# A change to a kernel

A Trainium2 kernel in raw Bass. Each change is traced through the code before it is run; then its result is given, and at the end why.

## The inputs

From the reference program:

~~~python
kernel_name = 'mk_recurrent_d1_jaxref_r8_e9e358'
_drawn_inputs = setup_inputs
def setup_inputs(seed: int=0):
    np.random.seed(seed)
    _w = jnp.asarray
    def _L0_attn_setup():
        import jax, jax.numpy as jnp
        import numpy as np
        D_MODEL = 128
        NUM_HEADS = 16
        HEAD_DIM = D_MODEL // NUM_HEADS
        WINDOW = 128
        SCALE = HEAD_DIM ** (-0.5)
        key = jax.random.key(seed)
        ks = jax.random.split(key, 5)
        B, S = (2, 256)
        x = jax.random.normal(ks[0], (B, S, D_MODEL), dtype=jnp.float32)
        init = lambda k: jax.random.normal(k, (D_MODEL, D_MODEL), dtype=jnp.float32) * D_MODEL ** (-0.5)
        return {'x': x, 'Wq': init(ks[1]), 'Wk': init(ks[2]), 'Wv': init(ks[3]), 'Wo': init(ks[4])}
    _L0_attn_in = _L0_attn_setup()
    def _L0_ffn_setup():
        import jax, jax.numpy as jnp
        import numpy as np
        E, D, F = (8, 128, 512)
        B, S = (4, 256)
        def _layernorm(x, g, b, eps=1e-05):
            mu = jnp.mean(x, axis=-1, keepdims=True)
            var = jnp.var(x, axis=-1, keepdims=True)
            return (x - mu) * jax.lax.rsqrt(var + eps) * g + b
        key = jax.random.key(seed)
        ks = jax.random.split(key, 5)
        return {'input_features': jax.random.normal(ks[0], (B, S, D), jnp.float32), 'centroids': jax.random.normal(ks[1], (E, D), jnp.float32) * 0.1, 'ln_g': jnp.ones((E, D), jnp.float32), 'ln_b': jnp.zeros((E, D), jnp.float32), 'w1': jax.random.normal(ks[2], (E, F, D), jnp.float32) * (1.0 / np.sqrt(D).astype(np.float32)), 'b1': jnp.zeros((E, F), jnp.float32), 'w2': jax.random.normal(ks[3], (E, D, F), jnp.float32) * (1.0 / np.sqrt(F).astype(np.float32)), 'b2': jnp.zeros((E, D), jnp.float32)}
    _L0_ffn_in = _L0_ffn_setup()
    _d = {'L0_attn_x': _L0_attn_in['x'], 'L0_attn_Wq': _L0_attn_in['Wq'], 'L0_attn_Wk': _L0_attn_in['Wk'], 'L0_attn_Wv': _L0_attn_in['Wv'], 'L0_attn_Wo': _L0_attn_in['Wo'], 'L0_ffn_centroids': _L0_ffn_in['centroids'], 'L0_ffn_ln_g': _L0_ffn_in['ln_g'], 'L0_ffn_ln_b': _L0_ffn_in['ln_b'], 'L0_ffn_w1': _L0_ffn_in['w1'], 'L0_ffn_b1': _L0_ffn_in['b1'], 'L0_ffn_w2': _L0_ffn_in['w2'], 'L0_ffn_b2': _L0_ffn_in['b2']}
    _x0 = _d['L0_attn_x']
    _d['L0_attn_x'] = jax.random.normal(jax.random.fold_in(jax.random.key(seed), 1), (4, 512, 128), dtype=_x0.dtype)
    del _x0
    return _d
def setup_inputs(seed=0):
    import zlib
    import numpy as np
    out = dict(_drawn_inputs(seed))
    spreads = {'L0_ffn_ln_g': (1.0, 0.6),
     'L0_ffn_ln_b': (0.0, 0.8),
     'L0_ffn_b1': (0.0, 0.8),
     'L0_ffn_b2': (0.0, 0.8)}
    factors = {}
    for name, (base, spread) in spreads.items():
        noise = np.random.default_rng([zlib.crc32(name.encode()), seed]).standard_normal(out[name].shape)
        drawn = base * np.exp(spread * noise) if base else spread * noise
        out[name] = jnp.asarray(drawn.astype(out[name].dtype))
    for name, factor in factors.items():
        out[name] = (out[name] * factor).astype(out[name].dtype)
    return out
~~~

## The kernel

This version passes the check below. Parts that the changes do not touch are left out, as marked.

~~~python
from contextlib import ExitStack
import concourse.bass as bass
from concourse import mybir
ALU = mybir.AluOpType
ACT = mybir.ActivationFunctionType
AX = mybir.AxisListType
F32 = mybir.dt.float32
F32R = mybir.dt.float32r
BF16 = mybir.dt.bfloat16
I32 = mybir.dt.int32
U32 = mybir.dt.uint32
P = 128
def build(nc, x, w_attn, small, w_ffn, b2, ident_in, out):
    T, D = x.shape
    B = 4
    S = T // B
    NT = T // P
    QT = S // P
    DH = 8
    H = D // DH
    G = H // 4
    SCALE = DH ** -0.5
    E = b2.shape[0]
    F = 512
    FC = F // P
    EPS = 1e-5
    NS = (T - E) // P + E
    NX = NS + 2
    ROW = D + 1
    UNITS = B * G
    STEPS = UNITS * QT
    LAG = 2
    QRING = 6
    RING = 3
    VW = DH + 1
    BASE0 = QT * 2
    FFN_AT = STEPS // 2
    W1W, B1W, W2W = F, FC, FC * D
    O_B1, O_W2, O_B2 = W1W, W1W + B1W, W1W + B1W + W2W
    WW = O_B2 + D
    ST1 = W1W + B1W
    ST2 = W2W + D
    def q_tiles(kt):
        return max(0, kt - 1), min(QT, kt + 2)
    tasks = []
    for t in range(-1, STEPS + 8):
        u, kt = divmod(t, QT)
        g, b = u % G, u // G
        if t == -1:
            tasks += [(t, "max_t", 0), (t, "max_t", 1)]
            continue
# ... lines 52 to 60 stand in the diff
            tasks.append((t, "q_proj", b + 1))
        if kt == 3 and g == 0 and b + 1 < B:
# ... lines 63 to 69 left out
    TURNS = (NS + 3) // 4
    assert TURNS == 6 and len({t for t, _, _ in tasks if t >= 0}) == len(tasks) - 2
    number = {(kind, arg): m for m, (_, kind, arg) in enumerate(tasks)}
    END = max(t for t, _, _ in tasks) + 1
    def tasks_at(t):
        return [(kind, arg) for at, kind, arg in tasks if at == t]
    with ExitStack() as ctx:
        def sb(name, shape, dt=F32):
            return ctx.enter_context(nc.sbuf_tensor(name, shape, dt)).ap()
        def sem(name):
            return ctx.enter_context(nc.semaphore(name))
        ident = sb("ident", [P, P])
        before = sb("before", [P, P], BF16)
        ones_b = sb("ones_b", [P, P], BF16)
        xn = sb("xn", [P, NT, D])
# ... lines 85 to 92 stand in the diff
        qhl = sb("qhl", [P, 2, S], F32R)
        khl = sb("khl", [P, 2, S], F32R)
        qst = sb("qst", [P, QRING, 4, S], F32R)
        kst = sb("kst", [P, 2, G, S], F32R)
        mneg = sb("mneg", [P, 2, 4 * QT])
        mT = sb("mT", [4 * QT, 2, P], F32R)
        probs = sb("probs", [P, RING, 4, 3 * P])
        oT = sb("oT", [P, 2, S])
# ... lines 101 to 104 left out
        gtmp = sb("gtmp", [P, 2, QT * D])
        stats = sb("stats", [P, NT, 6])
        mv = sb("mv", [P, NT, 2])
        vare = sb("vare", [P, NT])
        rstd = sb("rstd", [P, NT])
# ... lines 110 to 115 left out
        stage1, stage2, hid = [], [], []
        for par in range(2):
            stage1.append(pool_ws[:, o:o + ST1])
            o += ST1
        for par in range(2):
            stage2.append(pool_ws[:, o:o + ST2])
            o += ST2
        for par in range(2):
            hid.append(pool_ws[:, o:o + F])
            o += F
        zT = sb("zT", [P, NS * P])
        s_of = [s0] + [zT[:, S * (b - 1):S * b].rearrange("p (c d) -> p c d", d=D) for b in range(1, B)]
# ... lines 128 to 130 left out
        aff = sb("aff", [P, NT, E])
# ... lines 132 to 134 left out
        firstw = sb("firstw", [P, E])
# ... lines 136 to 143 left out
        npad = sb("npad", [P, E])
        ends = sb("ends", [P, E])
# ... lines 146 to 153 stand in the diff
        z_dram = nc.dram_tensor("z_dram", (NS * P, ROW), F32, kind="Internal").ap()
        f_dram = nc.dram_tensor("f_dram", (T + NS * P, D), F32, kind="Internal").ap()
        x_in = [sem(f"x_in{b}") for b in range(B)]
# ... lines 157 to 159 left out
        w_in = sem("w_in")
        consts_set = sem("consts_set")
        vp_set = sem("vp_set")
        qst_zero = sem("qst_zero")
        kst_ones = sem("kst_ones")
        var_done = sem("var_done")
        rstd_done = sem("rstd_done")
# ... lines 167 to 173 left out
        hi_done = sem("hi_done")
        lo_done = sem("lo_done")
        q_placed = [sem(f"q_placed{r}") for r in range(QRING // 2)]
        k_placed = [sem(f"k_placed{r}") for r in range(2)]
        s_full = sem("s_full")
        s_max = sem("s_max")
# ... lines 180 to 182 left out
        exp_done = sem("exp_done")
        p_masked = sem("p_masked")
        pv_done = sem("pv_done")
        pv_copied = sem("pv_copied")
        misc_full = sem("misc_full")
        misc_empty = sem("misc_empty")
# ... lines 189 to 196 left out
        route = sem("route")
        rowtot_done = sem("rowtot_done")
        slots_done = sem("slots_done")
        experts_done = sem("experts_done")
# ... lines 201 to 206 left out
        zs_in = sem("zs_in")
        dest_copied = sem("dest_copied")
# ... lines 209 to 216 stand in the diff
        sending = sem("sending")
        h_full = sem("h_full")
# ... lines 219 to 221 left out
        y_copied = sem("y_copied")
        y_sent = [sem(f"y_sent{r}") for r in range(2)]
        f_in = [sem(f"f_in{b}") for b in range(B)]
        x_again = [sem(f"x_again{b}") for b in range(B)]
        gate_in = sem("gate_in")
        gate_exp = sem("gate_exp")
        gate_plus = sem("gate_plus")
# ... lines 229 to 240 stand in the diff
            o = (tile * H + h) * VW
            return vp[:, o:o + 32]
        def s_width(qt):
            lo, hi = q_tiles(qt)
# ... lines 245 to 250 left out
        def _(sp):
            def load_x(b):
                sp.dma_start(xn[:, QT * b:QT * (b + 1), :], x_tok[:, QT * b:QT * (b + 1), :]).then_inc(x_in[b], 16)
            load_x(0)
            sp.dma_start(ident[:], ident_in).then_inc(ident_in_s, 16)
            sp.dma_start(wqk, w_attn).then_inc(proj_in, 16)
# ... lines 257 to 293 stand in the diff
                if u % 2 == 0 and u + 4 < UNITS:
                    place_q(u // 2 + 2)
# ... lines 296 to 299 left out
                if u == 4:
                    sp.wait_ge(z_sent, 16 * NT)
                    sp.dma_start(zs, z_dram.rearrange("(j p) r -> p j r", p=P)).then_inc(zs_in, 16)
                if u == FFN_AT // QT - 1:
                    sp.wait_ge(y_sent[0], 16 * ((NS + 1) // 2))
                    sp.wait_ge(y_sent[1], 16 * (NS // 2))
                    for c in range(B):
# ... lines 307 to 313 stand in the diff
        def _(pe):
            def turn_x(b):
                pe.wait_ge(xn_done, b + 1)
                for c in range(QT):
                    mm = nc.tensor.transpose(ps[:, b, P * c:P * (c + 1)], xn[:, QT * b + c, :], ident[:])
# ... lines 319 to 330 left out
            def maxima_item(n):
                u, rest = divmod(n, 2 * QT)
                qt, jj = divmod(rest, 2)
                b, g, r = u // G, u % G, u % QRING
                lo, hi = q_tiles(qt)
                if rest == 0:
                    pair, nr = u // 2, QRING // 2
                    pe.wait_ge(q_placed[pair % nr], 16 * 12 * (pair // nr + 1))
                    pe.wait_ge(k_placed[b % 2], 16 * 3 * (b // 2 + 1))
                if n >= 2:
                    pe.wait_ge(s_max, n - 1)
                for i in range(2):
                    mm = nc.tensor.matmul(ps[:, SM + 2 * (n % 2) + i, 0:P * (hi - lo)],
                                          qst[0:96, r, 2 * jj + i, P * qt:P * (qt + 1)],
                                          kst[0:96, b % 2, g, P * lo:P * hi], start=True, stop=True)
                mm.then_inc(s_full, 1)
            def score(t, j):
                u, kt = divmod(t, QT)
# ... lines 349 to 361 stand in the diff
                b, g = u // G, u % G
                lo, hi = q_tiles(kt)
                pe.wait_ge(p_masked, t + 1)
                if kt == 0 and u >= 1:
                    pe.wait_ge(pv_copied, u)
# ... lines 367 to 371 left out
            def task(kind, arg):
                m = number[kind, arg]
                if m >= 1:
                    pe.wait_ge(misc_empty, m)
                dst = bank(MISC)
                if kind == "max_t":
                    pe.wait_ge(s_max, 2 * QT * (arg + 1))
# ... lines 379 to 399 stand in the diff
                    mm = project(dst, 1, arg)
                elif kind == "o_turn":
                    pe.wait_ge(pv_copied, arg + 1)
                    for qt in range(QT):
                        mm = nc.tensor.transpose(dst[:, P * qt:P * (qt + 1)], oT[:, arg % 2, P * qt:P * (qt + 1)],
                                                 ident[:])
                elif kind == "on_turn":
                    pe.wait_ge(o_normed, G * (arg + 1))
                    for qt in range(QT):
                        mm = nc.tensor.transpose(dst[:, P * qt:P * (qt + 1)], on[:, qt, :], ident[:])
                elif kind == "wo":
                    pe.wait_ge(on_turned, arg + 1)
                    for qt in range(QT):
                        mm = nc.tensor.matmul(dst[:, P * qt:P * (qt + 1)], onT[:, P * qt:P * (qt + 1)], wqk[:, 3, :],
# ... lines 414 to 419 stand in the diff
                    pe.wait_ge(h_act, j - 1)
                for c in range(FC):
                    mm = nc.tensor.matmul(ps[:, 2 * par + c // 2, P * (c % 2):P * (c % 2) + P],
# ... lines 423 to 435 left out
            def feed_forward():
                pe.wait_ge(exp_done, 4 * FFN_AT)
                pe.wait_ge(s_max, BASE0 * (FFN_AT // QT + 2))
                pe.wait_ge(zs_in, 16)
                for n in range(TURNS):
# ... lines 441 to 448 stand in the diff
                hidden(2, 0)
                output(1, 1)
# ... lines 451 to 465 left out
                turn_x(b)
                values(b)
# ... lines 468 to 477 stand in the diff
                more = t < STEPS - 2 * QT
                if t < STEPS:
                    score(t, 0)
# ... lines 481 to 489 stand in the diff
                for kind, arg in tasks_at(t):
                    task(kind, arg)
        @block.vector
        def _(dve):
            steps = [0]
            def link(ins):
                steps[0] += 1
                ins.then_inc(route, 1)
                dve.wait_ge(route, steps[0])
# ... lines 499 to 509 left out
            def norm(b):
                dve.wait_ge(rstd_done, b + 1)
                for c in range(QT * b, QT * (b + 1)):
                    last = nc.vector.tensor_scalar(xn[:, c, :], xn[:, c, :], mv[:, c, 0:1], rstd[:, c:c + 1],
                                                   ALU.subtract, ALU.mult)
                last.then_inc(xn_done, 1)
            def copy_xT(b):
                dve.wait_ge(xnT_full, b + 1)
                nc.vector.tensor_copy(xnT[:, S * b:S * (b + 1)], bank(b)).then_inc(xnT_done, 1)
            def low_part(b, which, src):
                dve.wait_ge(hi_done, 2 * b + which + 1)
                hl = (qhl, khl)[which]
                return nc.vector.tensor_tensor(hl[:, 1, :], src, hl[:, 0, :].bitcast(F32), ALU.subtract)
            def maxima(n):
                u, rest = divmod(n, 2 * QT)
                qt, jj = divmod(rest, 2)
                dve.wait_ge(s_full, n + 1)
                if rest == 0 and u >= 2:
                    dve.wait_ge(misc_full, number["max_t", u - 2] + 1)
                dst = mneg[:, u % 2, :].rearrange("p (j q) -> p j q", q=QT)[:, 2 * jj:2 * jj + 2, qt]
# ... lines 530 to 541 stand in the diff
                if kind == "max_t":
                    if arg >= 2:
                        dve.wait_ge(m_placed[(arg - 2) % QRING], 16 * ((arg - 2) // QRING + 1))
                    nc.vector.tensor_copy(mT[:, arg % 2, :], src[0:4 * QT, 0:P]).then_inc(m_turned, 1)
# ... lines 546 to 552 stand in the diff
                    link(nc.vector.tensor_tensor(aff[:], aff[:], amax.unsqueeze(2).broadcast_to([P, NT, E]), ALU.is_equal))
                    dve.wait_ge(consts_set, 6)
# ... lines 555 to 564 left out
                elif kind == "prefix":
# ... lines 566 to 574 left out
                    link(nc.vector.tensor_tensor(offs[:, 1:E], offs[:, 1:E], scan[:, 0:E - 1, NT - 1], ALU.subtract))
                    link(nc.vector.tensor_tensor(scan[:], scan[:], offs.unsqueeze(2).broadcast_to([P, E, NT]), ALU.add))
# ... lines 577 to 595 stand in the diff
                    dve.wait_ge(lo_done, 2 * arg + which + 1)
                    dve.sem_inc(misc_empty, 1)
                elif kind == "o_turn":
# ... lines 599 to 602 left out
                    if g == 0 and b >= 1:
                        dve.wait_ge(misc_full, number["on_turn", b - 1] + 1)
                    dst = on[:, :, 32 * g:32 * g + 32].rearrange("p q (j d) -> p q j d", d=DH)
                    nc.vector.tensor_tensor(dst, t4[:, :, :, 0:DH],
                                            rden[:, arg % 2, :, :].unsqueeze(3).broadcast_to([P, QT, 4, DH]),
# ... lines 608 to 619 stand in the diff
                    last = nc.vector.tensor_scalar(hid[par][:, P * c:P * (c + 1)], ps[:, 2 * par, P * c:P * (c + 1)],
                                                   stage1[par][:, F + c:F + c + 1], 0.0, ALU.add, ALU.max)
                last.then_inc(h_dve, 1)
            def copy_y(j, par):
                dve.wait_ge(y_full, j + 1)
                if not isinstance(j, int):
                    dve.wait_ge(y_sent[par], 8 * (j - par))
                elif j >= 2:
# ... lines 628 to 697 stand in the diff
                if 4 <= t < 4 + B:
                    dve.wait_ge(rstd2_done, t - 3)
                    for c in range(QT * (t - 4), QT * (t - 3)):
# ... lines 701 to 715 stand in the diff
                act.wait_ge(v_full, b + 1)
                if b == 0:
# ... lines 718 to 732 left out
            def exponentials(t, j):
                u, kt = divmod(t, QT)
                lo, hi = q_tiles(kt)
                n = 4 * t + j
# ... lines 737 to 744 stand in the diff
                if kind in ("q_proj", "k_proj"):
                    act.wait_ge(misc_full, m + 1)
                    high_part(arg, 0 if kind == "q_proj" else 1, src)
                elif kind == "on_turn":
                    act.wait_ge(misc_full, m + 1)
                    if arg >= 1:
                        act.wait_ge(misc_full, number["wo", arg - 1] + 1)
# ... lines 752 to 758 stand in the diff
                    act.wait_ge(s_ready, arg + 1)
                    act.sem_inc(misc_empty, 1)
            def relu_half(j, par):
                act.wait_ge(h_full, j + 1)
                for c in range(FC // 2):
                    cc = c + FC // 2
# ... lines 765 to 770 stand in the diff
            high_part(0, 1, bank(5))
            for b in range(B):
# ... lines 773 to 794 stand in the diff
                    exponentials(t, 2)
                    exponentials(t, 3)
# ... lines 797 to 803 left out
        def _(pool):
            steps = [0]
            def link(ins):
                steps[0] += 1
                ins.then_inc(pool_step, 1)
                pool.wait_ge(pool_step, steps[0])
            def rsqrt(b, m, v, r, done):
                c = slice(QT * b, QT * (b + 1))
                link(nc.gpsimd.tensor_scalar(v[:, c], m[:, c, 1], EPS, None, ALU.add))
                nc.gpsimd.tensor_tensor(r[:, c], v[:, c], mhalf[:, c], ALU.pow).then_inc(done, 1)
# ... lines 814 to 841 left out
            def feed_forward():
# ... lines 843 to 846 left out
                    send_y(2 * i + 1, 1)
                send_y(NS - 1, (NS - 1) % 2)
# ... lines 849 to 865 stand in the diff
            nc.gpsimd.iota(firstw[:], [[-1, E]], base=E, channel_multiplier=0,
# ... lines 867 to 876 left out
            for t in range(END + 1):
# ... lines 878 to 899 left out
                for b in range(B):
                    zb = zrow[:, QT * b:QT * (b + 1), 0:D]
                    gt = gtmp[:, b % 2, :].rearrange("p (c d) -> p c d", d=D)
                    if t == gate_at(b) - 1:
# ... lines 904 to 907 left out
                        nc.gpsimd.tensor_tensor(zb, zb, xn[:, QT * b:QT * (b + 1), :], ALU.add).then_inc(gate_in, 1)
                    if t == gate_at(b):
# ... lines 910 to 928 stand in the diff
    import concourse.bacc as bacc
# ... lines 930 to 932 left out
    E, F, D = a["ffn_w1"].shape
# ... lines 934 to 937 left out
    w2 = a["ffn_w2"].reshape(E, D, F // 128, 128).transpose(3, 0, 2, 1).reshape(128, E, F // 128 * D)
# ... lines 939 to 945 stand in the diff
    }
    nc = bacc.Bacc("TRN2", target_bir_lowering=False, num_devices=1)
    arrays, args = {}, []
    for name in _INS:
        v = np.ascontiguousarray(laid[name])
        arrays[f"in_{name}_dram"] = v
        args.append(nc.dram_tensor(f"in_{name}_dram", v.shape, mybir.dt.from_np(v.dtype), kind="ExternalInput").ap())
    args.append(nc.dram_tensor("out_0_dram", (x.shape[0] * x.shape[1], D), F32, kind="ExternalOutput").ap())
# ... lines 954 to 956 left out
~~~

## The check

Each version is built for the chip and then run in the instruction-level simulator with its race detector on. The run must end, and the outputs must be finite and agree with the reference within bounds. A version can fail by a data race, a semaphore race, a deadlock, NaN or inf, wrong values, a read of memory that it has not written, or a refusal by the build. The simulator fills memory that was never written with NaN and refuses most reads of bytes that still belong to an earlier tile.

## Change 1, to the kernel above

~~~diff
--- before.py
+++ after.py
@@ -52,9 +52,9 @@
         if t == 0:
             tasks.append((t, "affinity", 0))
         if t == 2:
+            tasks.append((t, "aff_turn", 0))
+        if t == 5:
             tasks.append((t, "prefix", 0))
-        if t == 5:
-            tasks.append((t, "bias1", 0))
         if kt == 0 and 1 <= u and u + 1 < UNITS:
             tasks.append((t, "max_t", u + 1))
         if kt == 1 and g == 0 and b + 1 < B:
@@ -85,8 +85,9 @@
         zrow = sb("zrow", [P, NT, ROW])
         xnT = sb("xnT", [P, T])
         wqk = sb("wqk", [P, 4, D])
-        features = sb("features", [P, 3, E])
-        cent, lng, lnb = (features[:, n, :] for n in range(3))
+        features = sb("features", [P, 4, E])
+        cent32 = features.rearrange("p n e -> p (n e)")
+        lng, lnb = features[:, 1, :], features[:, 2, :]
         wall = sb("wall", [P, E, WW])
         wall_flat = wall.rearrange("p e w -> p (e w)")
         vp = sb("vp", [P, NT * H * VW + 32 - VW])
@@ -146,8 +147,10 @@
         offs = sb("offs", [P, E])
         slotf = sb("slotf", [P, NT])
         slot = sb("slot", [P, NT], I32)
-        starts = sb("starts", [1, NX, E])
-        expf = sb("expf", [1, NX])
+        starts = sb("starts", [P, NX, E])
+        expf = sb("expf", [P, NX])
+        tile_gain = aff.rearrange("p c e -> p (c e)")[:, 0:NS]
+        tile_bias = aff.rearrange("p c e -> p (c e)")[:, NS:2 * NS]
         expert = sb("expert", [1, NX], I32)
         ps = ctx.enter_context(nc.psum_tensor("ps", [P, 8, 512], F32))
         ST, SM, PV, MISC = 0, 2, 6, 7
@@ -209,8 +212,8 @@
         z_turned = sem("z_turned")
         zT_dve = sem("zT_dve")
         zT_act = sem("zT_act")
-        b1_done = sem("b1_done")
-        w1_folded = sem("w1_folded")
+        aff_copied = sem("aff_copied")
+        gain_made = sem("gain_made")
         w1_staged = sem("w1_staged")
         w2_staged = sem("w2_staged")
         dest_staged = sem("dest_staged")
@@ -229,12 +232,15 @@
         gate_rec = sem("gate_rec")
         gate_done = sem("gate_done")
         pool_step = sem("pool_step")
-        res_done = sem("res_done")
+        res_done = [sem(f"res_done{b}") for b in range(B)]
         stored = sem("stored")
         def bank(n):
             return ps[:, n, :]
         def gate_at(b):
-            return FFN_AT + 3 + 4 * b
+            return FFN_AT + 2 + 6 * b
+        ST_MORE = 4 * (STEPS - 2 * QT)
+        def st_bank(n):
+            return ST + n % 2 if n < ST_MORE else ST + n % 4
         def raw(ap):
             return ap.bitcast(F32)
         def lhs_v(tile, h):
@@ -257,37 +263,48 @@
             for b in range(1, B):
                 load_x(b)
             sp.dma_start(features, small).then_inc(small_in, 16)
+            def q_slots(pair, slots):
+                half, r = pair % 2, 2 * pair % QRING
+                for slot_n, part in slots:
+                    for j in range(4):
+                        sp.dma_start(raw(qst[32 * slot_n + 8 * j:32 * slot_n + 8 * j + 8, r:r + 2, j, :]),
+                                     raw(qhl[64 * half + 16 * j:64 * half + 16 * j + 16, part, :])
+                                     ).then_inc(q_placed[pair % (QRING // 2)], 16)
+            def k_slots(b, slots):
+                for slot_n, part in slots:
+                    sp.dma_start(raw(kst[32 * slot_n:32 * slot_n + 32, b % 2, :, :]),
+                                 raw(khl[:, part, :])).then_inc(k_placed[b % 2], 16)
+            Q_HI, Q_LO, K_HI, K_LO = [(0, 0), (1, 0)], [(2, 1)], [(0, 0), (2, 0)], [(1, 1)]
             def place_q(pair):
-                b, half, r = pair // 2, pair % 2, 2 * pair % QRING
-                sp.wait_ge(lo_done, 2 * b + 1)
                 if pair < QRING // 2:
                     sp.wait_ge(qst_zero, pair + 1)
                 else:
                     sp.wait_ge(st_full, 16 * (2 * pair - QRING + 2))
-                for slot_n, part in enumerate((0, 0, 1)):
-                    for j in range(4):
-                        sp.dma_start(raw(qst[32 * slot_n + 8 * j:32 * slot_n + 8 * j + 8, r:r + 2, j, :]),
-                                     raw(qhl[64 * half + 16 * j:64 * half + 16 * j + 16, part, :])
-                                     ).then_inc(q_placed[pair % (QRING // 2)], 16)
+                sp.wait_ge(lo_done, 2 * (pair // 2) + 1)
+                q_slots(pair, Q_HI + Q_LO)
             def place_k(b):
                 sp.wait_ge(lo_done, 2 * b + 2)
                 if b >= 2:
                     sp.wait_ge(st_full, 16 * G * (b - 1))
-                for slot_n, part in enumerate((0, 1, 0)):
-                    sp.dma_start(raw(kst[32 * slot_n:32 * slot_n + 32, b % 2, :, :]),
-                                 raw(khl[:, part, :])).then_inc(k_placed[b % 2], 16)
+                k_slots(b, K_HI + K_LO)
             def place_m(u):
                 sp.wait_ge(m_turned, u + 1)
                 if u >= QRING:
                     sp.wait_ge(st_full, 16 * (u - QRING + 1))
                 sp.dma_start(raw(qst[96:97, u % QRING, :, :]), raw(mT[:, u % 2, :])).then_inc(m_placed[u % QRING], 16)
-            place_q(0)
-            place_k(0)
+            sp.wait_ge(qst_zero, 1)
+            sp.wait_ge(hi_done, 1)
+            q_slots(0, Q_HI)
+            sp.wait_ge(hi_done, 2)
+            k_slots(0, K_HI)
+            sp.wait_ge(lo_done, 2)
+            q_slots(0, Q_LO)
+            k_slots(0, K_LO)
             place_q(1)
+            place_m(0)
+            place_m(1)
             sp.dma_start(wall[:, :, 0:O_B2], w_ffn).then_inc(w_in, 16)
             sp.dma_start(wall[:, :, O_B2:WW], b2.partition_broadcast(P)).then_inc(w_in, 16)
-            place_m(0)
-            place_m(1)
             sp.wait_ge(pre_made, 2)
             sp.dma_start(z_dram.rearrange("(j p) r -> p j r", p=P), zs).then_inc(z_cleared, 16)
             for u in range(UNITS):
@@ -307,7 +324,7 @@
                         sp.dma_start(zrow[:, QT * c:QT * (c + 1), 0:D], f_tok[:, QT * c:QT * (c + 1), :]
                                      ).then_inc(f_in[c], 16)
             for b in range(B):
-                sp.wait_ge(res_done, b + 1)
+                sp.wait_ge(res_done[b], 1)
                 sp.dma_start(out_tok[:, QT * b:QT * (b + 1), :], s_of[b]).then_inc(stored, 16)
             sp.wait_ge(stored, 16 * B)
         @block.tensor
@@ -349,13 +366,16 @@
                 b, g = u // G, u % G
                 n = 4 * t + j
                 lo, hi = q_tiles(kt)
+                if n == ST_MORE:
+                    pe.wait_ge(s_max, BASE0 * UNITS)
                 if kt == 0 and j == 0:
                     pe.wait_ge(m_placed[u % QRING], 16 * (u // QRING + 1))
                     if u == 0:
                         pe.wait_ge(kst_ones, 1)
                 if n >= 2:
-                    pe.wait_ge(exp_done, n - 1)
-                nc.tensor.matmul(ps[:, ST + n % 2, 0:P * (hi - lo)], kst[0:97, b % 2, g, P * kt:P * (kt + 1)],
+                    ahead = 2 if n < ST_MORE + 2 else 4
+                    pe.wait_ge(exp_done, n - ahead + 1)
+                nc.tensor.matmul(ps[:, st_bank(n), 0:P * (hi - lo)], kst[0:97, b % 2, g, P * kt:P * (kt + 1)],
                                  qst[0:97, u % QRING, j, P * lo:P * hi], start=True, stop=True).then_inc(st_full, 1)
             def weighted(t):
                 u, kt = divmod(t, QT)
@@ -379,21 +399,18 @@
                     mm = nc.tensor.transpose(dst[0:4 * QT, 0:P], mneg[:, arg % 2, :], ident[:])
                 elif kind == "affinity":
                     pe.wait_ge(small_in, 16)
-                    for c in range(NT):
-                        mm = nc.tensor.matmul(dst[:, E * c:E * (c + 1)], xnT[:, P * c:P * (c + 1)], cent[:],
-                                              start=True, stop=True)
+                    for b in range(B):
+                        mm = nc.tensor.matmul(dst[32 * b:32 * b + 32, :], cent32, xnT[:, S * b:S * (b + 1)],
+                                              start=True, stop=True, skip_group_check=True)
+                elif kind == "aff_turn":
+                    pe.wait_ge(aff_copied, 1)
+                    for qt in range(QT):
+                        mm = nc.tensor.transpose(dst[:, P * qt:P * (qt + 1)], oT[:, 1, P * qt:P * (qt + 1)], ident[:])
                 elif kind == "prefix":
                     pe.wait_ge(rowtot_done, 1)
                     pe.wait_ge(consts_set, 6)
                     nc.tensor.matmul(dst[:, 0:E], before[:], rowtot[:], start=True, stop=True)
                     mm = nc.tensor.matmul(dst[:, E:2 * E], ones_b[:], rowtot[:], start=True, stop=True)
-                elif kind == "bias1":
-                    pe.wait_ge(w_in, 32)
-                    for e in range(E):
-                        for c in range(FC):
-                            mm = nc.tensor.matmul(dst[:, FC * e + c:FC * e + c + 1],
-                                                  wall[:, e, P * c:P * (c + 1)], lnb[:, e:e + 1],
-                                                  start=True, stop=True)
                 elif kind == "q_proj":
                     mm = project(dst, 0, arg)
                 elif kind == "k_proj":
@@ -414,6 +431,9 @@
                                               start=True, stop=True)
                 mm.then_inc(misc_full, 1)
             def hidden(j, par):
+                if isinstance(j, int) and j == 0:
+                    pe.wait_ge(zT_dve, TURNS // 2)
+                    pe.wait_ge(zT_act, TURNS // 2)
                 pe.wait_ge(w1_staged, j + 1)
                 if not isinstance(j, int) or j >= 2:
                     pe.wait_ge(h_dve, j - 1)
@@ -441,8 +461,6 @@
                     for c in range(4 * n, min(4 * n + 4, NS)):
                         mm = nc.tensor.transpose(ps[:, n, P * (c % 4):P * (c % 4) + P], zs[:, c, 0:D], ident[:])
                     mm.then_inc(z_turned, 1)
-                pe.wait_ge(zT_dve, TURNS // 2)
-                pe.wait_ge(zT_act, TURNS // 2)
                 hidden(0, 0)
                 hidden(1, 1)
                 output(0, 0)
@@ -468,10 +486,12 @@
             pe.wait_ge(xnT_done, B)
             pe.wait_ge(lo_done, 2)
             pe.wait_ge(v_done, B)
-            for n in range(2 * BASE0):
+            for n in range(BASE0 + 1):
                 maxima_item(n)
-            for kind, arg in tasks_at(-1):
-                task(kind, arg)
+            task("max_t", 0)
+            for n in range(BASE0 + 1, 2 * BASE0):
+                maxima_item(n)
+            task("max_t", 1)
             for t in range(END):
                 if t == FFN_AT:
                     feed_forward()
@@ -481,9 +501,8 @@
                     score(t, 1)
                     if more:
                         maxima_item(2 * BASE0 + 2 * t)
+                        maxima_item(2 * BASE0 + 2 * t + 1)
                     score(t, 2)
-                    if more:
-                        maxima_item(2 * BASE0 + 2 * t + 1)
                     score(t, 3)
                 if LAG <= t < STEPS + LAG:
                     weighted(t - LAG)
@@ -530,12 +549,9 @@
                 a = SM + 2 * (n % 2)
                 nc.vector.tensor_reduce(dst, ps[:, a:a + 2, 0:s_width(qt)], AX.X, ALU.max,
                                         negate=True).then_inc(s_max, 1)
-            def copy_pv(u):
-                dve.wait_ge(pv_done, QT * (u + 1))
-                nc.vector.tensor_copy(oT[:, u % 2, :], bank(PV)).then_inc(pv_copied, 1)
             def task(kind, arg):
                 m = number[kind, arg]
-                if kind in ("on_turn", "wo"):
+                if kind == "on_turn" or (kind == "wo" and arg < B - 1):
                     return
                 dve.wait_ge(misc_full, m + 1)
                 src = bank(MISC)
@@ -546,7 +562,13 @@
                     dve.wait_ge(m_turned, arg + 1)
                     dve.sem_inc(misc_empty, 1)
                 elif kind == "affinity":
-                    nc.vector.tensor_copy(aff.rearrange("p c e -> p (c e)"), src[:, 0:NT * E]).then_inc(misc_empty, 1)
+                    nc.vector.tensor_copy(oT[:, 1, :], src).then_inc(aff_copied, 1)
+                    dve.wait_ge(aff_copied, 1)
+                    dve.sem_inc(misc_empty, 1)
+                elif kind == "aff_turn":
+                    nc.vector.tensor_copy(aff.rearrange("p (b q) e -> p q b e", q=QT),
+                                          src.rearrange("p (q b w) -> p q b w", b=B, w=32)[:, :, :, 0:E]
+                                          ).then_inc(misc_empty, 1)
                     dve.wait_ge(misc_empty, m + 1)
                     link(nc.vector.tensor_reduce(amax[:], aff[:], AX.X, ALU.max))
                     nc.vector.engine_nop().then_inc(amax_done, 1)
@@ -577,19 +599,23 @@
                     link(nc.vector.tensor_tensor(scan[:], scan[:], oneh[:], ALU.mult))
                     link(nc.vector.tensor_reduce(slotf[:], scan.rearrange("p e c -> p c e"), AX.X, ALU.add))
                     nc.vector.tensor_scalar(slot[:], slotf[:], -1.0, None, ALU.add).then_inc(slots_done, 1)
-                    link(nc.vector.tensor_tensor(starts[:], starts[:], ends[0:1, :].unsqueeze(1).broadcast_to([1, NX, E]),
+                    link(nc.vector.tensor_tensor(starts[:], starts[:], ends.unsqueeze(1).broadcast_to([P, NX, E]),
                                                  ALU.is_ge))
                     link(nc.vector.tensor_reduce(expf[:], starts[:], AX.X, ALU.add))
-                    nc.vector.tensor_scalar(expert[:], expf[:], float(E - 1), None, ALU.min).then_inc(experts_done, 1)
+                    link(nc.vector.tensor_scalar(expf[:], expf[:], float(E - 1), None, ALU.min))
+                    nc.vector.tensor_copy(expert[:], expf[0:1, :]).then_inc(experts_done, 1)
+                    link(nc.vector.tensor_scalar(expf[:], expf[:], -1.0, float(E), ALU.mult, ALU.add))
+                    link(nc.vector.tensor_tensor(starts[:], firstw.unsqueeze(1).broadcast_to([P, NX, E]),
+                                                 expf.unsqueeze(2).broadcast_to([P, NX, E]), ALU.is_equal))
+                    picked = gtmp[:, 0, 0:NS * E].rearrange("p (j e) -> p j e", e=E)
+                    for table, of_tile in ((lng, tile_gain), (lnb, tile_bias)):
+                        link(nc.vector.tensor_tensor(picked, starts[:, 0:NS, :],
+                                                     table.unsqueeze(1).broadcast_to([P, NS, E]), ALU.mult))
+                        link(nc.vector.tensor_reduce(of_tile, picked, AX.X, ALU.add))
+                    dve.sem_inc(gain_made, 1)
                     dve.wait_ge(ea_done, 1)
                     link(nc.vector.tensor_scalar(ea[:], ea[:], 1.0, None, ALU.add))
                     nc.vector.reciprocal(alpha[:], ea[:]).then_inc(alpha_done, 1)
-                elif kind == "bias1":
-                    wb = wall[:, :, O_B1:O_W2]
-                    nc.vector.tensor_tensor(wb, wb, src[:, 0:E * FC].rearrange("p (e c) -> p e c", c=FC),
-                                            ALU.add).then_inc(b1_done, 1)
-                    dve.wait_ge(b1_done, 1)
-                    dve.sem_inc(misc_empty, 1)
                 elif kind in ("q_proj", "k_proj"):
                     which = 0 if kind == "q_proj" else 1
                     low_part(arg, which, src).then_inc(lo_done, 1)
@@ -608,12 +634,16 @@
                                             ALU.mult).then_inc(o_normed, 1)
                     dve.wait_ge(o_normed, arg + 1)
                     dve.sem_inc(misc_empty, 1)
+                elif kind == "wo":
+                    dve.wait_ge(gate_done, B)
+                    dve.wait_ge(x_again[arg], 16)
+                    zb, sv = zrow[:, QT * arg:QT * (arg + 1), 0:D], s_of[arg]
+                    link(nc.vector.tensor_tensor(sv, src.rearrange("p (c d) -> p c d", d=D), zb, ALU.mult))
+                    nc.vector.tensor_tensor(sv, sv, xn[:, QT * arg:QT * (arg + 1), :], ALU.add).then_inc(res_done[arg], 1)
             def expert_of(j):
                 return dve.value_load(expert[0:1, bass.ds(j, 1)], min_val=0, max_val=E - 1)
             def stage_1(e, par):
                 nc.vector.tensor_copy(stage1[par], wall_flat[:, bass.ds(e * WW, ST1)]).then_inc(w1_staged, 1)
-            def stage_2(e, par):
-                nc.vector.tensor_copy(stage2[par], wall_flat[:, bass.ds(e * WW + O_W2, ST2)]).then_inc(w2_staged, 1)
             def relu_half(j, par):
                 dve.wait_ge(h_full, j + 1)
                 for c in range(FC // 2):
@@ -628,70 +658,69 @@
                     dve.wait_ge(y_sent[par], 16 * (j // 2))
                 nc.vector.tensor_tensor(ysb[:, par, :], ps[:, 4 + par, 0:P], stage2[par][:, W2W:W2W + D],
                                         ALU.add).then_inc(y_copied, 1)
-            def first_half(j, par):
+            def slot_tile(j, par, before):
                 e = expert_of(j + 2)
                 relu_half(j, par)
+                if before is not None:
+                    copy_y(before, 1 - par)
                 dve.wait_ge(h_act, j + 1)
                 dve.wait_ge(h_dve, j + 1)
                 stage_1(e, par)
-            def second_half(j, par):
-                e = expert_of(j + 2)
-                copy_y(j, par)
-                dve.wait_ge(y_copied, j + 1)
-                stage_2(e, par)
             def feed_forward():
+                dve.wait_ge(gain_made, 1)
+                dve.wait_ge(z_turned, 1)
                 for n in range(0, TURNS, 2):
                     dve.wait_ge(z_turned, n + 1)
-                    w = P * (min(4 * n + 4, NS) - 4 * n)
-                    nc.vector.tensor_copy(zT[:, 4 * P * n:4 * P * n + w], ps[:, n, 0:w]).then_inc(zT_dve, 1)
+                    for c in range(4 * n, min(4 * n + 4, NS)):
+                        last = nc.vector.tensor_scalar(zT[:, P * c:P * (c + 1)], ps[:, n, P * (c % 4):P * (c % 4) + P],
+                                                       tile_gain[:, c:c + 1], tile_bias[:, c:c + 1], ALU.mult, ALU.add)
+                    last.then_inc(zT_dve, 1)
                 dve.wait_ge(z_turned, TURNS)
                 dve.wait_ge(dest_copied, 1)
                 dve.wait_ge(experts_done, 1)
+                dve.wait_ge(w_in, 32)
                 for j in range(2):
                     stage_1(expert_of(j), j)
-                    stage_2(expert_of(j), j)
-                first_half(0, 0)
-                first_half(1, 1)
-                second_half(0, 0)
-                first_half(2, 0)
-                second_half(1, 1)
+                slot_tile(0, 0, None)
+                slot_tile(1, 1, 0)
+                slot_tile(2, 0, 1)
                 with dve.Fori(1, NS // 2) as i:
-                    first_half(2 * i + 1, 1)
-                    second_half(2 * i, 0)
-                    first_half(2 * i + 2, 0)
-                    second_half(2 * i + 1, 1)
+                    slot_tile(2 * i + 1, 1, 2 * i)
+                    slot_tile(2 * i + 2, 0, 2 * i + 1)
                 copy_y(NS - 1, (NS - 1) % 2)
             nc.vector.memset(oneF[:], 1.0).then_inc(consts_set, 1)
             nc.vector.memset(ones_b[:], 1.0).then_inc(consts_set, 1)
             nc.vector.memset(vp[:], 1.0).then_inc(vp_set, 1)
-            for b in range(B):
+            def first_moments(b):
                 dve.wait_ge(x_in[b], 16)
                 moments(b, xn, stats, mv).then_inc(var_done, 1)
-                if b == 0:
-                    norm(0)
-                    copy_xT(0)
-                    low_part(0, 0, bank(4)).then_inc(lo_done, 1)
-                    low_part(0, 1, bank(5)).then_inc(lo_done, 1)
+            first_moments(0)
+            norm(0)
+            first_moments(1)
+            copy_xT(0)
+            first_moments(2)
+            low_part(0, 0, bank(4)).then_inc(lo_done, 1)
+            first_moments(3)
+            low_part(0, 1, bank(5)).then_inc(lo_done, 1)
             for b in range(1, B):
                 norm(b)
-                copy_xT(b)
-            for n in range(2 * BASE0):
+                if b >= 2:
+                    copy_xT(b - 1)
+            copy_xT(B - 1)
+            for n in range(BASE0 + 1):
                 maxima(n)
-            for kind, arg in tasks_at(-1):
-                task(kind, arg)
+            task("max_t", 0)
+            for n in range(BASE0 + 1, 2 * BASE0):
+                maxima(n)
+            task("max_t", 1)
             for t in range(END + 1):
                 if t == FFN_AT:
                     feed_forward()
-                more = t < STEPS - 2 * QT
-                if more:
-                    maxima(2 * BASE0 + 2 * t)
-                u, kt = divmod(t, QT)
-                if kt == 2 and 1 <= u <= UNITS:
-                    copy_pv(u - 1)
                 if t >= 1:
                     for kind, arg in tasks_at(t - 1):
                         task(kind, arg)
-                if more:
+                if t < STEPS - 2 * QT:
+                    maxima(2 * BASE0 + 2 * t)
                     maxima(2 * BASE0 + 2 * t + 1)
                 if 2 <= t < 2 + B:
                     moments(t - 2, xn, stats, mv2).then_inc(var2_done, 1)
@@ -701,15 +730,13 @@
                         last = nc.vector.tensor_scalar(zrow[:, c, 0:D], xn[:, c, :], mv2[:, c, 0:1],
                                                        rstd2[:, c:c + 1], ALU.subtract, ALU.mult)
                     last.then_inc(z_done, 1)
-                if 8 <= t < 8 + E:
-                    w = wall[:, t - 8, 0:F]
-                    if t == 8:
-                        dve.wait_ge(b1_done, 1)
-                    nc.vector.tensor_scalar(w, w, lng[:, t - 8:t - 7], None, ALU.mult).then_inc(w1_folded, 1)
                 for b in range(B):
-                    if t == gate_at(b) + 1:
-                        dve.wait_ge(gate_plus, b + 1)
-                        nc.vector.reciprocal(gtmp[:, b % 2, :], gtmp[:, b % 2, :]).then_inc(gate_rec, 1)
+                    c = t - gate_at(b) - 1
+                    if 0 <= c < QT:
+                        if c == 0:
+                            dve.wait_ge(gate_plus, b + 1)
+                        gt = gtmp[:, b % 2, D * c:D * (c + 1)]
+                        nc.vector.reciprocal(gt, gt).then_inc(gate_rec, 1)
         @block.scalar
         def _(act):
             def values(b):
@@ -737,8 +764,15 @@
                 act.wait_ge(st_full, n + 1)
                 if j == 0 and t >= RING:
                     act.wait_ge(pv_done, t - RING + 1)
-                nc.scalar.activation(probs[:, t % RING, j, 0:P * (hi - lo)], ps[:, ST + n % 2, 0:P * (hi - lo)],
+                nc.scalar.activation(probs[:, t % RING, j, 0:P * (hi - lo)], ps[:, st_bank(n), 0:P * (hi - lo)],
                                      ACT.Exp, scale=SCALE).then_inc(exp_done, 1)
+            def copy_pv(u):
+                act.wait_ge(pv_done, QT * (u + 1))
+                if u == 1:
+                    act.wait_ge(misc_full, number["aff_turn", 0] + 1)
+                if u >= 2:
+                    act.wait_ge(misc_full, number["o_turn", u - 2] + 1)
+                nc.scalar.activation(oT[:, u % 2, :], bank(PV), ACT.Copy).then_inc(pv_copied, 1)
             def task(kind, arg):
                 m = number[kind, arg]
                 src = bank(MISC)
@@ -752,7 +786,7 @@
                     nc.scalar.activation(onT[:], src, ACT.Copy).then_inc(on_turned, 1)
                     act.wait_ge(on_turned, arg + 1)
                     act.sem_inc(misc_empty, 1)
-                elif kind == "wo":
+                elif kind == "wo" and arg < B - 1:
                     act.wait_ge(misc_full, m + 1)
                     nc.scalar.activation(s_of[arg],
                                          src.rearrange("p (c d) -> p c d", d=D), ACT.Copy).then_inc(s_ready, 1)
@@ -765,6 +799,17 @@
                     last = nc.scalar.activation(hid[par][:, P * cc:P * (cc + 1)], ps[:, 2 * par + 1, P * c:P * (c + 1)],
                                                 ACT.Relu, bias=stage1[par][:, F + cc:F + cc + 1])
                 last.then_inc(h_act, 1)
+            def expert_of(j):
+                return act.value_load(expert[0:1, bass.ds(j, 1)], min_val=0, max_val=E - 1)
+            def stage_2(e, par):
+                nc.scalar.activation(stage2[par], wall_flat[:, bass.ds(e * WW + O_W2, ST2)], ACT.Copy
+                                     ).then_inc(w2_staged, 1)
+            def slot_tile(j, par):
+                e = expert_of(j + 1)
+                relu_half(j, par)
+                if not isinstance(j, int) or j >= 1:
+                    act.wait_ge(y_copied, j)
+                stage_2(e, 1 - par)
             act.wait_ge(qk0_full, 1)
             high_part(0, 0, bank(4))
             act.wait_ge(qk0_full, 2)
@@ -773,22 +818,33 @@
                 values(b)
             for t in range(END + 1):
                 if t == FFN_AT:
+                    act.wait_ge(gain_made, 1)
                     for n in range(1, TURNS, 2):
                         act.wait_ge(z_turned, n + 1)
-                        w = P * (min(4 * n + 4, NS) - 4 * n)
-                        nc.scalar.activation(zT[:, 4 * P * n:4 * P * n + w], ps[:, n, 0:w], ACT.Copy
-                                             ).then_inc(zT_act, 1)
-                    relu_half(0, 0)
+                        for c in range(4 * n, min(4 * n + 4, NS)):
+                            last = nc.scalar.activation(zT[:, P * c:P * (c + 1)], ps[:, n, P * (c % 4):P * (c % 4) + P],
+                                                        ACT.Identity, scale=tile_gain[:, c:c + 1],
+                                                        bias=tile_bias[:, c:c + 1])
+                        last.then_inc(zT_act, 1)
+                    act.wait_ge(z_turned, TURNS)
+                    act.wait_ge(dest_copied, 1)
+                    act.wait_ge(experts_done, 1)
+                    act.wait_ge(w_in, 32)
+                    stage_2(expert_of(0), 0)
+                    slot_tile(0, 0)
                     with act.Fori(0, (NS - 1) // 2) as i:
-                        relu_half(2 * i + 1, 1)
-                        relu_half(2 * i + 2, 0)
+                        slot_tile(2 * i + 1, 1)
+                        slot_tile(2 * i + 2, 0)
+                u, kt = divmod(t, QT)
+                if kt == 2 and 1 <= u <= UNITS:
+                    copy_pv(u - 1)
                 if t < STEPS:
                     exponentials(t, 0)
                     exponentials(t, 1)
                 if t >= 1:
                     for kind, arg in tasks_at(t - 1):
                         task(kind, arg)
-                if t == 2:
+                if t == 4:
                     act.wait_ge(amax_done, 1)
                     nc.scalar.activation(ea[:], amax[:], ACT.Exp, scale=-1.0).then_inc(ea_done, 1)
                 if t < STEPS:
@@ -849,17 +905,20 @@
             nc.gpsimd.memset(mhalf[:], -0.5).then_inc(pool_step, 1)
             steps[0] += 1
             pool.wait_ge(pool_step, steps[0])
-            for r in range(QRING // 2):
+            def clear_q(r):
                 nc.gpsimd.memset(raw(qst[:, 2 * r:2 * r + 2, :, :]), 0.0).then_inc(qst_zero, 1)
-                if r == 0:
-                    pool.wait_ge(var_done, 1)
-                    rsqrt(0, mv, vare, rstd, rstd_done)
-            for b in range(1, B):
+            def first_rstd(b):
                 pool.wait_ge(var_done, b + 1)
                 rsqrt(b, mv, vare, rstd, rstd_done)
+            clear_q(0)
+            first_rstd(0)
+            clear_q(1)
+            for b in range(1, B):
+                first_rstd(b)
             pool.wait_ge(rstd_done, B)
             nc.gpsimd.memset(raw(kst[96:97, :, :, :]), 1.0).then_inc(kst_ones, 1)
             pool.wait_ge(kst_ones, 1)
+            clear_q(2)
             link(nc.gpsimd.memset(before[:], 1.0))
             nc.gpsimd.affine_select(out=before[:], in_=before[:], compare_op=ALU.is_gt, fill=0.0, base=0,
                                     pattern=[[1, P]], channel_multiplier=-1).then_inc(consts_set, 1)
@@ -910,19 +969,19 @@
                         pool.wait_ge(gate_exp, b + 1)
                         nc.gpsimd.tensor_scalar(gtmp[:, b % 2, :], gtmp[:, b % 2, :], 1.0, None, ALU.add
                                                 ).then_inc(gate_plus, 1)
-                    if t == gate_at(b) + 2:
-                        pool.wait_ge(gate_rec, b + 1)
+                    if t == gate_at(b) + QT + 1:
+                        pool.wait_ge(gate_rec, QT * (b + 1))
                         nc.gpsimd.tensor_tensor(zb, zb, gt, ALU.mult).then_inc(gate_done, 1)
                         pool.wait_ge(gate_done, b + 1)
                         pool.dma_start(xn[:, QT * b:QT * (b + 1), :], x_tok[:, QT * b:QT * (b + 1), :]
                                        ).then_inc(x_again[b], 16)
                     wo_at = [tt for tt, k, a in tasks if (k, a) == ("wo", b)][0]
-                    if t == max(wo_at + 2, gate_at(b) + 4) or (t == END and wo_at + 2 > END):
+                    if b < B - 1 and t == max(wo_at + 2, gate_at(b) + QT + 3):
                         pool.wait_ge(s_ready, b + 1)
                         pool.wait_ge(x_again[b], 16)
                         sv = s_of[b]
                         link(nc.gpsimd.tensor_tensor(sv, sv, zb, ALU.mult))
-                        nc.gpsimd.tensor_tensor(sv, sv, xn[:, QT * b:QT * (b + 1), :], ALU.add).then_inc(res_done, 1)
+                        nc.gpsimd.tensor_tensor(sv, sv, xn[:, QT * b:QT * (b + 1), :], ALU.add).then_inc(res_done[b], 1)
 _INS = ["x", "w_attn", "small", "w_ffn", "b2", "ident_in"]
 def kernel(**inputs):
     import numpy as np
@@ -939,7 +998,7 @@
     laid = {
         "x": x.reshape(-1, D),
         "w_attn": np.stack([w.T for w in (wq, wk, a["attn_Wv"], a["attn_Wo"])], 1),
-        "small": np.stack([a["ffn_centroids"].T, a["ffn_ln_g"].T, a["ffn_ln_b"].T], 1),
+        "small": np.stack([a["ffn_centroids"].T, a["ffn_ln_g"].T, a["ffn_ln_b"].T, a["ffn_centroids"].T], 1),
         "w_ffn": np.concatenate([w1, b1, w2], 2),
         "b2": a["ffn_b2"],
         "ident_in": np.eye(128, dtype=np.float32),
~~~

### Trace

1. The diff in order.
 - Tasks: `aff_turn` at t=2, `prefix` at 5, `bias1` gone.
 - Buffers: `features` gains a fourth table; `starts` and `expf` grow to 128 partitions; `tile_gain` and `tile_bias` are views of `aff`.
 - Semaphores: `aff_copied`, `gain_made`, `res_done[b]`.
 - `gate_at` and `st_bank`.
 - SP: placement in hi/lo parts; `wall` loads after `place_m`.
 - PE: wider score banks at the end, affinity by column tiles, startup maxima split.
 - DVE: the last `wo`, routing tail, `slot_tile`, reciprocals in quarters.
 - ACT: `copy_pv`, `stage_2`, odd z banks.
 - Pool: startup order, residuals only for b<3.

2. Constants: NT=16, E=8, NS=23, NX=25, STEPS=64, FFN_AT=32, BASE0=8. The task times 0, 2 and 5 are the ones used before, so the uniqueness assertion holds. SBUF growth is 32 bytes; the other widened tiles already reserved their bytes on every partition.

3. Affinity. `cent32` is [128, 32] and the outputs are `dst[32*b:32*b+32, :]`, with start partitions 0, 32, 64, 96 and 512 fp32, one bank. The groups sit in different quadrants, which the Trainium skill's PSUM page calls independent. DVE copies all 128 rows to `oT[:, 1, :]`. The transpose puts score w of batch b, tile q at column 128q+32b+w. The view `"p (q b w) -> p q b w"` cut to 0:8 matches `"p (b q) e -> p q b e"`, since token tile c=4b+q. Is `oT[:, 1]` overwritten too early? `copy_pv(1)` on ACT waits for `number["aff_turn", 0] + 1`. Closed.

4. Waits around routing. PE `aff_turn` waits `aff_copied` 1, made by DVE at its t=1. `rowtot_done` and `amax_done` come from DVE t=3; PE needs the first at t=5, ACT the second at t=4. DVE reaches `prefix` at t=6 with `ea_done` already obtainable. Pool's wait on `slots_done` is in left-out lines; `z_done` itself begins only at DVE t=4, and the verdict does not rest on an unseen earlier wait.

5. Gains. `firstw` is E−e, from base E and step −1. `expf` becomes E−expert after the clamp to 7, so `is_equal` gives the one-hot. `ends` comes from the `ones_b` product, equal on all partitions. The copy to `expert` reads `expf` before the later in-place write on the same FIFO engine. Each dependent read follows a `link`, including both passes over `picked`. Columns 0:23 and 23:46 fit in the 128 columns of `aff`. `lng` is ordered after `small_in` through PE's affinity and `misc_full`. z·g+b before W1 equals the removed folding of W1 and b1. `gain_made` follows a waited link; ACT and DVE both wait for it.

6. `picked` in `gtmp[:, 0]` is used at DVE t=6, while gates start at t=33, after pool's feed-forward, which follows DVE's copies of y. No overlap.

7. Removed `bias1` took `w_in` with it. DVE and ACT now each wait `w_in, 32` before staging. SP issues those loads after `m_turned` 2. This needs only startup maxima: PE issues items 0..8, `max_t` 0 with `s_max` 8, items 9..15, `max_t` 1; DVE mirrors it exactly.

8. Startup. DVE's `norm(0)` needs pool's `first_rstd(0)`, which needs `var_done` 1, already issued. `copy_xT(1)` still comes after both `low_part` calls, so PE waits on `xnT_done` 2 still imply banks 4 and 5 were read. `norm(2)` before `copy_xT(1)` needs only pool. SP hi DMAs read `qhl[:, 0]` while DVE writes part 1: disjoint. The totals 12·16 and 3·16 are unchanged. `clear_q(2)` is late, but `place_q(2)` waits `qst_zero` 3.

9. Score banks. ST_MORE=224. Before n=224 PE waits `s_max` 128; maxima number 16+112=128. n=224 uses bank 0 after exp 222; 225 uses bank 1 after exp 223; 226 uses bank 2 and 227 bank 3, free of maxima; 228 uses bank 0 and waits `exp_done` 225, so exp 224 is done. ACT uses the same `st_bank`. Closed.

10. Ordinary steps. PE item 17+2t waits `s_max` 16+2t, and DVE supplies it at t−1. DVE takes tasks of t−1 first; PE has issued them. `copy_pv(u-1)` at ACT t=4u+2 needs weighted(4u−1), at PE t=4u+1, whose exponentials are done. PE weighted(4u) then waits `pv_copied` u. The last copy is at t=66. Reuse of `oT` parity waits for the earlier `o_turn`.

11. Feed-forward. ACT `slot_tile(j)` does its relu, waits `y_copied` j, then writes `stage2[1-par]`, last read by output and copy of j−1. j=0 writes the unused second buffer. Middle j=2: `hid[0]` needs output(0) complete; DVE has done `copy_y(0)` in tile 1, and ACT gets it from `h_full` 3, since matmuls complete in order. DVE covers tiles 0..22 and copies 0..21, then 22; its last stage reads expert 24, within NX=25. ACT reads at most 23. For `copy_y(2i, 0)` the wait is 16i, for `copy_y(2i+1, 1)` also 16i: i earlier sends.
 Does a cycle form? Output(0) needs `w2_staged` 1, made before ACT's first relu; output(2) needs 3, made after `y_copied` 1, and PE issues output(0) earlier. DVE tile 1 needs `h_act` 2, which ACT gives before its wait on y. None forms. `stage2` may overlay z scratch, and ACT waits `z_turned` TURNS and `dest_copied` as DVE does. The bias read in `copy_y` is ordered through `w2_staged` and `y_full`, insofar as PE's output waits on it; those lines are left out.

12. Gates: gate_at is 34, 40, 46, 52. Reciprocals for b=0 run at t=35..38, pool multiplies at 39 on `gate_rec` 4. The same `gtmp` half returns at 46. For b=3 pool finishes at 57. The last `wo` on DVE waits `gate_done` 4 and `x_again[3]`, and writes `s_of[3]` after every zT read. It leaves `misc_empty` alone, harmless if it is the last task, as its dependence on the last unit indicates. `res_done[b]` has one producer each.

13. The riskiest new access is ACT's write of `stage2`, closed by `act.wait_ge(y_copied, j)`; next are the score banks 2 and 3, closed by `pe.wait_ge(s_max, BASE0 * UNITS)`. No printed line shows a fault, so a pass is forecast, with some doubt left in unseen pool and output waits.

Verdict before the run: it passes the check (chance of passing: 82 in 100).

### Result

The version failed with a data race.

~~~text
RaceCondition: Single-core race (core 0)
WRITE(expf) without proper synchronization with prior op READ(expf) which is DVE instruction #157, but this WRITE is only synchronized with DVE instructions through #156.
Prior Instruction I-2187 : DVE TensorCopy wait:S[route]>=20 out=[dt.int32@expert_set:[[25, 1], [1, 25]]] in=[dt.float32@expf_set:[[25, 1], [1, 25]]]  update:S[experts_done]++1
Current Instruction I-2188 : DVE TensorScalarPtr out=[dt.float32@expf_set:[[25, 128], [1, 25]]] in=[dt.float32@expf_set:[[25, 128], [1, 25]], -1, 8] op0=AluOpType.mult reverse0=False op1=AluOpType.add reverse1=False apply_transpose=False is_tensor_scalar_addr=False is_scalar_tensor_tensor=False is_tensor_tensor_scan=False negate_second_output=False  update:S[route]++1
~~~

## Trying a fix

The message names the write of `expf` in I-2188, the multiply by -1 and add of 8. The prior read is I-2187, the copy of `expf[0:1, :]` to `expert`, DVE instruction #157. The last `link` before it covers DVE instructions only through #156, the `ALU.min`. The copy increments `experts_done`, which nothing waits on before the change's new in-place `expf` line. Step 5 relied on FIFO order; that is no completion wait. The Trainium skill's VectorE page likewise says DRAIN does not make a same-engine dependency safe. A repair can make DVE wait for the copy. Waiting on `experts_done` at 1 does so with the increment already there, keeping the semaphore's total at 1 for its other waiters. Of the other printed overwrites in this tail, those of `starts` and `picked` after the copy follow a linked reader.

~~~diff
--- before.py
+++ after.py
@@ -605,4 +605,5 @@
                     link(nc.vector.tensor_scalar(expf[:], expf[:], float(E - 1), None, ALU.min))
                     nc.vector.tensor_copy(expert[:], expf[0:1, :]).then_inc(experts_done, 1)
+                    dve.wait_ge(experts_done, 1)
                     link(nc.vector.tensor_scalar(expf[:], expf[:], -1.0, float(E), ALU.mult, ALU.add))
                     link(nc.vector.tensor_tensor(starts[:], firstw.unsqueeze(1).broadcast_to([P, NX, E]),
~~~

The wait holds the in-place write until #157 has finished, and the copy is the only increment printed for `experts_done`, so it cannot starve or pass early. No buffer or count changes. The remaining risk is a second fault behind this one: the run stopped at routing, so the new feed-forward handoffs, gates and last residual are untested. Their printed waits look complete, which makes a pass likely. Chance of passing: 85 in 100.

The patched version passed the check.

The run confirms that ordering the multiply behind the copy removes the reported race and that no second failure followed; the patched version was not run on a chip. The patch cures the fault. Writing E−expert to a separate buffer would also remove the overwrite; that was not run. One reading in the try is too wide: for "same-engine dependency", the skill page's DRAIN warning says "read-after-write".

## Why change 1 failed

The deciding rule comes from the message: a DVE write must be ordered by a wait or an explicit drain after an earlier DVE read of the same bytes. In the earlier kernel the conversion to `expert` was also unlinked and the last printed reader of `expf`, but no printed line wrote `expf` afterwards.

Harm on a chip was not run. The Trainium skill's VectorE page measures stale same-engine reads after writes. It describes a drain after the last input, yet says a next operation that is not held starts earlier.

The trace in hindsight. Step 5 went wrong: "The copy to `expert` reads `expf` before the later in-place write on the same FIFO engine." It named the exact pair and then closed it without a wait. Its next sentence, "Each dependent read follows a `link`", examined reads after writes; the reverse hazard needed the same test.

The printed code shows the gap. `link` is `ins.then_inc(route, 1)` followed by `dve.wait_ge(route, steps[0])`, and the copy bypasses it. In the failing version the printed DVE wait on `experts_done` stands in `feed_forward`, far later. The neighbouring `tensor_copy(oT[:, 1, :], src).then_inc(aff_copied, 1)` with `dve.wait_ge(aff_copied, 1)` shows how this kernel waits for its own engine's completion; the patched version follows that pattern.

Step 13 inherited the error when it said no printed line shows a fault. The score-bank count in step 9 holds on recount.

To carry over. To be checked when a change adds a Vector write, in place or not, of bytes that an earlier Vector instruction reads: that the reader's completion is waited on before the write, through its own increment or that of a later compute instruction on that engine, or that an explicit drain stands between; an in-order queue alone does not satisfy this race detector.
